# A change to a kernel

A Trainium2 kernel in raw Bass. Each change is traced through the code before it is run; then its result is given, and at the end why.

## The inputs

From the reference program:

~~~python
kernel_name = 'mk_adaln_ffn_d1_seqx_r8_489a11'
~~~

The reference program's inputs, by name, type and shape:

~~~text
x: float32 [8, 128, 256]
cond_2048: float32 [8, 256]
L0_cond_ada_w: float32 [256, 1536]
L0_cond_ada_b: float32 [1536]
L0_cond_qkv_w: float32 [256, 6144]
L0_cond_qkv_b: float32 [6144]
L0_cond_out_w: float32 [2048, 256]
L0_cond_out_b: float32 [256]
L0_cond_ffn_w1: float32 [256, 1024]
L0_cond_ffn_b1: float32 [1024]
L0_cond_ffn_w2: float32 [1024, 256]
L0_cond_ffn_b2: float32 [256]
L0_ffn_W_fc: float32 [1024, 256]
L0_ffn_W_proj: float32 [256, 1024]
~~~

## The kernel

This version passes the check below. Parts that the changes do not touch are left out, as marked.

~~~python
from contextlib import ExitStack
import concourse.bass as bass
from concourse import mybir
F32 = mybir.dt.float32
F32R = mybir.dt.float32r
BF16 = mybir.dt.bfloat16
ALU = mybir.AluOpType
ACT = mybir.ActivationFunctionType
AX = mybir.AxisListType
P = 128
B = 8
D = 256
KD = D // P
H = 16
HG = 4
NG = H // HG
SQ = 4
NQ = B // SQ
TQ = SQ * P
HID = 1024
NC = HID // P
UG = NQ * HG
NU = NG * UG
GROUP = 64
SCALE = float(P) ** -0.5
# ... lines 26 to 29 left out
SHIFT1, SCALE1, GATE1, SHIFT2, SCALE2, GATE2 = (KD * n for n in range(6))
NA = 6 * KD
QB, KB, VB = NA, NA + H, NA + 2 * H
# ... lines 33 to 35 left out
NBIAS = F2B + KD
BQ, BK, BV, BS, BO, BY = 0, 1, 2, 3, 4, 6
def adaln_block(nc, x, cond, ada_w, ada_b, qkv_w, qkv_b, out_w, out_b, ffn_w1, ffn_b1, ffn_w2, ffn_b2,
                w_fc, w_proj, out):
    ctx = ExitStack()
    with ctx:
        def sb(name, shape, dt=F32):
            return ctx.enter_context(nc.sbuf_tensor(name, shape, dt))
        def sem(name):
            return ctx.enter_context(nc.semaphore(name))
# ... lines 46 to 48 left out
        xfull = sb("xfull", [P, KD, TQ])
        x_hi = sb("x_hi", [P, KD, B * P], F32R)
        x_lo = sb("x_lo", [P, KD, B * P], F32R)
        raw_qk = sb("raw_qk", [P, 2 * KD, HG * P])
# ... lines 53 to 55 left out
        wqk_hi = sb("wqk_hi", [P, 2 * KD, HG * P], F32R)
        wqk_lo = sb("wqk_lo", [P, 2 * KD, HG * P], F32R)
        wv_hi = sb("wv_hi", [P, KD, HG * P], F32R)
        wv_lo = sb("wv_lo", [P, KD, HG * P], F32R)
# ... lines 60 to 76 stand in the diff
        o_hi = sb("o_hi", [P, TQ], F32R)
        o_lo = sb("o_lo", [P, TQ], F32R)
        negmax = sb("negmax", [P, 2, SQ])
        nbias = sb("nbias", [P, 2, SQ])
        rowsum = sb("rowsum", [P, 2, SQ])
# ... lines 82 to 94 left out
        bias = sb("bias", [P, NBIAS])
# ... lines 96 to 112 left out
        ada_w2 = xr[:, :, :].rearrange("p (k a) d -> p k (a d)", k=KD)
# ... lines 114 to 118 left out
        w1_chunks, wv_chunks, wo_chunks = (
            tuple(t.rearrange("p (c t) -> p c t", t=TQ) for t in (hi, lo)) for hi, lo in (
# ... lines 121 to 126 stand in the diff
        cond_in, arow_in, bias_in, ada1_in, ada2_in = (
            sem(n) for n in ("cond_in", "arow_in", "bias_in", "ada1_in", "ada2_in"))
        x_in = [sem(f"x{n}_in") for n in range(NQ)]
        wqk0_in = sem("wqk0_in")
        wqk_in, wv_in, wo_in, tern_in = sem("wqk_in"), sem("wv_in"), sem("wo_in"), sem("tern_in")
# ... lines 132 to 137 left out
        mod_a, mod_d, xs_hi, xs_lo = sem("mod_a"), sem("mod_d"), sem("xs_hi"), sem("xs_lo")
        x01_hi, xn0_done, xt0_done = sem("x01_hi"), sem("xn0_done"), sem("xt0_done")
        wqk_h, wqk_l, wv_h, wv_l, wo_h, wo_l = (
            sem(n) for n in ("wqk_h", "wqk_l", "wv_h", "wv_l", "wo_h", "wo_l"))
# ... lines 142 to 149 stand in the diff
            sem(n) for n in ("t_cast", "t_summed", "t_scaled", "t_thrd", "t_cmp", "t_q", "t_done"))
        gated, gt_mm, xr_done, xrt_mm, xrT_done = (
            sem(n) for n in ("gated", "gt_mm", "xr_done", "xrt_mm", "xrT_done"))
# ... lines 153 to 158 left out
        ones_set, root_done, rms_done, eps_set = sem("ones_set"), sem("root_done"), sem("rms_done"), sem("eps_set")
        block = ctx.enter_context(nc.Block())
        qkv_v = qkv_w.rearrange("(k p) (s g n) -> g s p k n", p=P, s=3, g=NG)
        out_v = out_w.rearrange("(g a p) d -> g p a d", g=NG, a=HG)
# ... lines 163 to 183 stand in the diff
            return (o2_hi, o2_lo) if isinstance(i, int) and i == NU - 2 else (o_hi, o_lo)
# ... lines 185 to 191 left out
        def _(sp):
# ... lines 193 to 240 left out
        def _(pool):
# ... lines 242 to 246 left out
            def lo_part(lo, raw, hi, hi_sem, count, lo_sem):
                pool.wait_ge(hi_sem, count)
                nc.gpsimd.tensor_tensor(lo, raw, hi.bitcast(F32), ALU.subtract).then_inc(lo_sem, 1)
            def wv_lo_part(k, count):
                lo_part(wv_lo[:, k, :], raw_v[:, k, :], wv_hi[:, k, :], wv_h, count, wv_l)
            def wqk_lo_part(a, count):
                s = slice(a * P, (a + 1) * P)
                lo_part(wqk_lo[:, :, s], raw_qk[:, :, s], wqk_hi[:, :, s], wqk_h, count, wqk_l)
# ... lines 255 to 279 left out
            def ternary_values(G):
                pool.wait_ge(t_q, G + 1)
                dst = t_w[:, G, :] if isinstance(G, int) else t_w[:, bass.ds(G, 1), :].rearrange("p g n -> p (g n)")
# ... lines 283 to 293 stand in the diff
                if last:
                    for n in W1_AT.get(j, ()):
                        w1_lo_part(n)
                    if j == 5:
                        ternary_signs(G)
                    if j == 6:
                        ternary_values(G)
                        rstd_of(2)
# ... lines 302 to 315 stand in the diff
            pool.wait_ge(xs_lo, KD)
            for k in range(KD):
                wv_lo_part(k, k + 1)
            wqk_lo_part(1, 2)
# ... lines 320 to 329 stand in the diff
                    if j == 1:
# ... lines 331 to 338 left out
        def _(act):
            def hi_part(hi, raw, hi_sem):
                nc.scalar.activation(hi, raw, ACT.Copy).then_inc(hi_sem, 1)
# ... lines 342 to 344 left out
            def wqk_hi_part(a, loaded, loads=wqk_in):
                act.wait_ge(loads, loaded)
                hi_part(wqk_hi[:, :, a * P:(a + 1) * P], raw_qk[:, :, a * P:(a + 1) * P], wqk_h)
            def wo_hi_part(n, loaded):
# ... lines 349 to 355 stand in the diff
                if e >= 1:
                    act.wait_ge(xs_lo, KD * e)
                for s in range(SQ):
                    b = quad * SQ + s
# ... lines 360 to 370 stand in the diff
            def biased_hi(hi, psum, at, ready, count, hi_sem):
                act.wait_ge(ready, count)
                act.nop(nofuse=True)
# ... lines 374 to 382 stand in the diff
                return (G, j - 1) if j else (G - 1, UG - 1)
            def copy_xrT(quad, src):
# ... lines 385 to 388 left out
            def w2_hi_part(n):
                act.wait_ge(w2_in, 16 * (n // 2 + 1))
                hi_part(w2_hi[:, n * TQ:(n + 1) * TQ], raw_w2[:, n % 2 * TQ:(n % 2 + 1) * TQ], w2_h)
# ... lines 392 to 428 stand in the diff
                        nc.scalar.activation(t_bf[:, :], t_raw[:, :, :].rearrange("p a b -> p (a b)"), ACT.Copy).then_inc(t_cast, 1)
                    if j in W2_AT and j != UG - 1:
                        w2_hi_part(W2_AT[j])
                    for n in W1_AT.get(j, ()):
# ... lines 433 to 444 stand in the diff
            nc.scalar.activation(bias[:, 0:NA], bank[6][:, 0:NA], ACT.Copy).then_inc(small_cp, 1)
            wqk_hi_part(0, 32, wqk0_in)
            modulate(0, SHIFT1, SCALE1, bank[0:2])
            for k in range(KD):
                wkeep_v(k, 16)
# ... lines 450 to 469 stand in the diff
            nc.scalar.activation(scratch[:, :], neg_half[:, :], ACT.Gelu)
            o_hi_part(NG - 1, UG - 1)
# ... lines 472 to 551 left out
        def _(dve):
# ... lines 553 to 564 left out
            def normalise(e, src):
# ... lines 566 to 575 left out
                for s in range(SQ):
                    n = e * SQ + s
                    m = nc.vector.tensor_scalar(xn_e[:, s, :], src[:, quad * SQ + s, :], mv[:, n, 0:1], rstd[:, n:n + 1],
                                                ALU.subtract, ALU.mult)
                    if e == 0 and s < SQ - 1:
# ... lines 581 to 587 stand in the diff
                if e:
                    dve.wait_ge(xs_lo, KD * e)
                for s in range(SQ):
                    b = quad * SQ + s
# ... lines 592 to 598 stand in the diff
                    between()
                dve.wait_ge(mod_d, e + 1)
# ... lines 601 to 613 stand in the diff
                    dve.wait_ge(xs_hi, count + k)
                    x_lo_part(quad, k)
            def plain_lo(lo, psum, hi, ready, count, lo_sem):
                dve.wait_ge(ready, count)
                nc.vector.tensor_tensor(lo, psum, hi.bitcast(F32), ALU.subtract).then_inc(lo_sem, 1)
# ... lines 619 to 627 stand in the diff
                nc.vector.scalar_tensor_tensor(out=lo[:, :], in0=bank[BO][:, :], scalar=bias[:, bass.ds(HG * G + VB + j % HG, 1)],
                                               in1=hi[:, :].bitcast(F32), op0=ALU.add, op1=ALU.subtract).then_inc(o_l, 1)
            def before(G, j, n):
                return (G, j - n) if j >= n else (G - 1, UG + j - n)
# ... lines 632 to 660 left out
            def ternary_compare(G, sign):
                dve.wait_ge(t_thrd, G + 1)
                w = t_bf[:, :].rearrange("p (s c) -> p s c", c=GROUP)
                dst = (t_up if sign > 0 else t_dn)[:, :].rearrange("p (s c) -> p s c", c=GROUP)
                nc.vector.scalar_tensor_tensor(out=dst, in0=w, scalar=float(sign), in1=t_thr[:, :].unsqueeze(2).broadcast_to([P, NS, GROUP]),
                                               op0=ALU.mult, op1=ALU.is_gt).then_inc(t_cmp, 1)
            def add_residual(quad):
                dve.wait_ge(gt_mm, quad + 1)
                for n in range(2):
                    s = slice(quad * SQ + 2 * n, quad * SQ + 2 * n + 2)
# ... lines 671 to 679 stand in the diff
                dve.wait_ge(s_mm, i + 1)
                nc.vector.tensor_reduce(negmax[:, j % 2, :], bank[BS][:, :].rearrange("p (s t) -> p s t", s=SQ),
# ... lines 682 to 688 stand in the diff
                if last and j == UG - 2:
                    add_residual(0)
                if last and j == UG - 1:
# ... lines 692 to 713 stand in the diff
            def ada_part(n, c0, c1, s0, src):
# ... lines 715 to 719 left out
                nc.vector.tensor_scalar(ada[:, s0:s0 + KD, :], ada[:, s0:s0 + KD, :], 1.0, None, ALU.add).then_inc(ada_ready, 1)
            ada_part(0, 0, GATE1, SCALE1, bank[5])
            modulate(0, SHIFT1, SCALE1, bank[0:2])
# ... lines 723 to 738 stand in the diff
            def h_lo_part(quad, c):
# ... lines 740 to 856 left out
        @block.tensor
# ... lines 858 to 894 stand in the diff
            def pv(G, j):
                a, quad = j % HG, j // HG
                pe.wait_ge(p_done, UG * G + j + 1)
                if isinstance(G, int) and UG * G + j == NU - 2:
                    pe.wait_ge(o_l, NU - 2)
                pe.wait_ge(v_done, UG * G + SQ * (quad + 1))
                for s in range(SQ):
# ... lines 902 to 952 stand in the diff
            pe.wait_ge(ident_set, 1)
# ... lines 954 to 960 left out
            def ada_product(c0, c1, w, dst):
                at = 0 if w is ada_w1 else GATE1
                for c in range(c0, c1):
                    for k in range(KD):
                        m = nc.tensor.matmul(dst[:, c * B:(c + 1) * B], w[:, k, (c - at) * P:(c - at + 1) * P],
                                             condT[:, k, :], start=k == 0, stop=k == KD - 1)
                m.then_inc(ada_mm, 1)
# ... lines 968 to 1013 left out
            nc.tensor.transpose(bank[4][:, 0:NBIAS - NA], brow, ident[0:NBIAS - NA, 0:NBIAS - NA]).then_inc(small_t, 1)
# ... lines 1015 to 1022 stand in the diff
            pe.wait_ge(mod_a, 2)
            pe.wait_ge(mod_d, 2)
            pe.wait_ge(ada2_in, 16)
# ... lines 1026 to 1039 stand in the diff
                    for c in range(KD):
# ... lines 1041 to 1048 left out
                m.then_inc(xrt_mm, 1)
# ... lines 1050 to 1057 stand in the diff
                if n >= 2:
# ... lines 1059 to 1215 left out
~~~

## The check

Each version is built for the chip and then run in the instruction-level simulator with its race detector on. The run must end, and the outputs must be finite and agree with the reference within bounds. A version can fail by a data race, a semaphore race, a deadlock, NaN or inf, wrong values, a read of memory that it has not written, or a refusal by the build. The simulator fills memory that was never written with NaN and refuses most reads of bytes that still belong to an earlier tile.

## Change 1, to the kernel above

~~~diff
--- before.py
+++ after.py
@@ -60,17 +60,27 @@
         wo_hi = sb("wo_hi", [P, HG, D], F32R)
         wo_lo = sb("wo_lo", [P, HG, D], F32R)
         w1_hi = sb("w1_hi", [P, KD * HID], F32R)
+        w1_lo_at = nc.sbuf_base
         w1_lo = sb("w1_lo", [P, KD * HID], F32R)
+        xc = nc.alloc_sbuf_tensor_at("xc", [P, 4, TQ], F32, offset=w1_lo_at)
         w2_hi = sb("w2_hi", [P, NC * D], F32R)
+        w2_lo_at = nc.sbuf_base
         w2_lo = sb("w2_lo", [P, NC * D], F32R)
+        ws = nc.alloc_sbuf_tensor_at("ws", [P, 4, HG * P], F32, offset=w2_lo_at)
         hid_at = nc.sbuf_base
         hid_hi = sb("hid_hi", [P, NC, TQ], F32R)
         hid_lo = sb("hid_lo", [P, NC, TQ], F32R)
         vals = nc.alloc_sbuf_tensor_at("vals", [P, B, HG * P], F32, offset=hid_at)
-        xn1 = nc.alloc_sbuf_tensor_at("xn1", [P, SQ, D], F32, offset=hid_at + NC * TQ * 4)
+        pairs_at = hid_at + NC * TQ * 4
+        q1T = nc.alloc_sbuf_tensor_at("q1T", [P, HG, TQ], F32, offset=pairs_at)
+        k1T = nc.alloc_sbuf_tensor_at("k1T", [P, HG, TQ], F32, offset=pairs_at + HG * TQ * 4)
+        xn1 = nc.alloc_sbuf_tensor_at("xn1", [P, SQ, D], F32, offset=pairs_at)
+        xq0 = nc.alloc_sbuf_tensor_at("xq0", [P, KD, TQ], F32, offset=pairs_at + 2 * TQ * 4)
         qT = sb("qT", [P, TQ])
         kT = sb("kT", [P, TQ])
+        o2_at = nc.sbuf_base
         o2_hi = sb("o2_hi", [P, TQ], F32R)
+        u3 = nc.alloc_sbuf_tensor_at("u3", [P, TQ], F32, offset=o2_at)
         o2_lo = sb("o2_lo", [P, TQ], F32R)
         prob = sb("prob", [P, 2, SQ, P])
         probT = sb("probT", [P, SQ, P])
@@ -121,6 +131,9 @@
                 (w1_hi[:, :], w1_lo[:, :]),
                 (wv_hi[:, :, :].rearrange("p a b -> p (a b)"), wv_lo[:, :, :].rearrange("p a b -> p (a b)")),
                 (wo_hi[:, :, :].rearrange("p a b -> p (a b)"), wo_lo[:, :, :].rearrange("p a b -> p (a b)"))))
+        xc_hi, xc_lo = (t[:, :].rearrange("p (c t) -> p c t", c=4) for t in (w1_hi, w1_lo))
+        ws_hi, ws_lo = (t[:, :].rearrange("p (c t) -> p c t", c=4) for t in (w2_hi, w2_lo))
+        p1, u2 = xfull[:, 0, :], xfull[:, 1, :]
         w1T = wqk_hi[:, :, :].rearrange("p a b -> p (a b)")
         w2T = wqk_lo[:, :, :].rearrange("p a b -> p (a b)")
         bank = [ctx.enter_context(nc.psum_tensor(f"bank{n}", [P, TQ], F32)) for n in range(8)]
@@ -142,8 +155,12 @@
         w1_h, w1_l, w2_h, w2_l = (sem(n) for n in ("w1_h", "w1_l", "w2_h", "w2_l"))
         q_mm, k_mm, s_mm, t_mm, v_mm, pv_mm, out_mm = (
             sem(n) for n in ("q_mm", "k_mm", "s_mm", "t_mm", "v_mm", "pv_mm", "out_mm"))
-        q_done, k_done, exp_done, p_done, v_done, o_h, o_l = (
-            sem(n) for n in ("q_done", "k_done", "exp_done", "p_done", "v_done", "o_h", "o_l"))
+        exp_done, p_done, v_done, o_h, o_l = (sem(n) for n in ("exp_done", "p_done", "v_done", "o_h", "o_l"))
+        q0_done, k0_done, q1_done, k1_done = (sem(n) for n in ("q0_done", "k0_done", "q1_done", "k1_done"))
+        p1_mm, p2_mm, p3_mm, p4_mm, p5_mm, p6_mm, p7_mm = (sem(f"p{n}_mm") for n in range(1, 8))
+        p1_cp, u2_cp, u3_cp = sem("p1_cp"), sem("u2_cp"), sem("u3_cp")
+        xc_raw, xc_h, xc_l = sem("xc_raw"), sem("xc_h"), sem("xc_l")
+        ws_raw, ws_h, ws_l = sem("ws_raw"), sem("ws_h"), sem("ws_l")
         max_done, nb_done, rinv_done, y_acc = (sem(n) for n in ("max_done", "nb_done", "rinv_done", "y_acc"))
         norm_done = sem("norm_done")
         t_cast, t_summed, t_scaled, t_thrd, t_cmp, t_q, t_done = (
@@ -163,21 +180,27 @@
         w2_v = ffn_w2.rearrange("(n c p) d -> n p c d", n=2, p=P)
         fc_v = w_fc.rearrange("(g n p) d -> g p n d", g=NG, p=P)
         proj_v = w_proj.rearrange("(m p) (g c) -> g p m c", p=P, g=NG)
-        V_AT = {1: (4, 5), 2: (6, 7), 5: (0, 1), 6: (2, 3)}
+        BE = BO + 1
+        PAIR_AT = {4: 0, 0: 1, 1: 2, 2: 3}
+        V_AT = {3: ((4, BQ), (5, BK), (6, BE), (7, BQ)), 5: ((0, BQ), (1, BK)), 6: ((2, BQ),), 7: ((3, BK),)}
+        V_LAST = {3: ((4, BQ), (5, BK)), 4: ((6, BE),), 5: ((7, BE),)}
+        WQK_AT = {3: 0, 5: 1, 7: 2, 0: 3}
         W1_AT = {3: (0, 1), 4: (2, 3)}
         W2_AT = {2: 0, 3: 1, 6: 2, 7: 3}
         ON_SCALAR = (3, 5)
         Y3 = (2, 3, 4, 5, 7, 2, 3, 6)
         V_FIRST = (BV, BO, BO + 1, BY)
-        def v_count(G, j, n):
-            return UG * G + SQ + 2 * {1: 0, 2: 1, 5: 2, 6: 3}[j] + n + 1
-        def group_units(G, js, last=False):
+        def v_count(G, b):
+            return UG * G + (b + 1 if b >= SQ else UG + b + 1)
+        def group_units(G, js):
             for j in js:
-                g, jj = (G, j) if j < UG else (G + 1, j - UG)
-                vs = V_AT.get(jj, ())
-                if last and jj in (5, 6):
-                    vs = ()
-                yield g, jj, vs, not (last and jj == UG - 1)
+                yield (G, j) if j < UG else (G + 1, j - UG)
+        def pair_head(G, j):
+            return (G + 1, 0) if j == 4 else (G, PAIR_AT[j])
+        def head(G, a):
+            return HG * G + a
+        def pair(G, a):
+            return HG * G + a - 1
         def cols(quad, s=None):
             return slice(quad * TQ, (quad + 1) * TQ) if s is None else slice((quad * SQ + s) * P, (quad * SQ + s + 1) * P)
         def head_output(i):
@@ -283,11 +306,33 @@
                 nc.gpsimd.tensor_tensor(dst.rearrange("p (s c) -> p s c", c=GROUP),
                                         t_up[:, :].rearrange("p (s c) -> p s c", c=GROUP),
                                         t_scale[:, :].unsqueeze(2).broadcast_to([P, NS, GROUP]), ALU.mult).then_inc(t_done, 1)
+            def weight_sums(G, a0=0):
+                n = 4 * G
+                s = slice(a0 * P, HG * P)
+                raw = ws
+                pool.wait_ge(wqk_in, 32 * G + 32)
+                nc.gpsimd.tensor_tensor(raw[:, 0, s], raw_qk[:, 2, s], raw_qk[:, 3, s], ALU.add).then_inc(ws_raw, 1)
+                nc.gpsimd.tensor_tensor(raw[:, 2, s], raw_qk[:, 0, s], raw_qk[:, 2, s], ALU.subtract).then_inc(ws_raw, 1)
+                pool.wait_ge(ws_raw, n + 1)
+                nc.gpsimd.tensor_tensor(raw[:, 1, s], raw[:, 0, s], raw_qk[:, 0, s], ALU.subtract).then_inc(ws_raw, 1)
+                pool.wait_ge(ws_raw, n + 3)
+                nc.gpsimd.tensor_tensor(raw[:, 3, s], raw_qk[:, 1, s], raw[:, 1, s], ALU.subtract).then_inc(ws_raw, 1)
+            def ws_lo_part(G, a):
+                s = slice(a * P, (a + 1) * P)
+                lo_part(ws_lo[:, :, s], ws[:, :, s], ws_hi[:, :, s], ws_h, pair(G, a), ws_l)
             def unit(G, j, last=False):
+                if j == 3 and not last:
+                    pool.wait_ge(p3_mm, pair(G, 3))
+                    weight_sums(G + 1)
                 normalise(UG * G + j, j)
                 if j == 0:
                     wqk_lo_part(3, HG * G + 4)
+                    if not isinstance(G, int):
+                        ws_lo_part(G, 3)
                 if j == 1:
+                    if isinstance(G, int):
+                        ws_lo_part(0, 2)
+                        ws_lo_part(0, 3)
                     wo_lo_part(0, 2 * G + 1)
                 if j == 2:
                     wo_lo_part(1, 2 * G + 2)
@@ -302,14 +347,12 @@
                     for n in {2: (0,), 3: (1,), 7: (2, 3)}.get(j, ()):
                         w2_lo_part(n)
                     return
-                if j == 3:
+                if j == 4:
                     for k in range(KD):
                         wv_lo_part(k, KD * G + KD + k + 1)
-                if j == 5:
-                    wqk_lo_part(0, HG * G + HG + 1)
-                    wqk_lo_part(1, HG * G + HG + 2)
-                if j == 6:
-                    wqk_lo_part(2, HG * G + HG + 3)
+                if j in (3, 5, 7):
+                    wqk_lo_part(WQK_AT[j], HG * G + HG + WQK_AT[j] + 1)
+                    ws_lo_part(G + 1, WQK_AT[j])
             rstd_of(0)
             pool.wait_ge(xn_done, 1)
             wqk_lo_part(0, 1)
@@ -320,10 +363,11 @@
             rstd_of(1)
             pool.wait_ge(xn_done, 2)
             wqk_lo_part(2, 3)
+            weight_sums(0, a0=2)
             for j in range(2):
                 unit(0, j)
             with pool.Fori(0, NG - 1) as G:
-                for g, j, _, _ in group_units(G, range(2, UG + 2)):
+                for g, j in group_units(G, range(2, UG + 2)):
                     unit(g, j)
                     if j == 0:
                         ternary_signs(G)
@@ -349,7 +393,7 @@
                 act.wait_ge(wo_in, loaded)
                 hi_part(wo_hi[:, 2 * n:2 * n + 2, :], raw_o[:, 2 * n:2 * n + 2, :], wo_h)
             def modulate(e, shift, scale, src):
-                quad = e % NQ
+                quad, xf = e % NQ, xfull if e else xq0
                 if e:
                     act.wait_ge(xt_done, e)
                 act.wait_ge(ada_ready, 1 if e < NQ else 2)
@@ -360,11 +404,11 @@
                     if e == 0:
                         act.wait_ge(xt0_done, s // 2 + 1)
                         src = bank[6:8] if s > 1 else (bank[BV], bank[BO])
-                    m = nc.scalar.activation(xfull[:, 0, s * P:(s + 1) * P], src[0][:, s * P:(s + 1) * P], ACT.Identity,
+                    m = nc.scalar.activation(xf[:, 0, s * P:(s + 1) * P], src[0][:, s * P:(s + 1) * P], ACT.Identity,
                                              bias=ada[:, shift, b:b + 1], scale=ada[:, scale, b:b + 1])
                 m.then_inc(mod_a, 1)
                 act.wait_ge(mod_a, e + 1)
-                hi_part(x_hi[:, 0, cols(quad)], xfull[:, 0, :], xs_hi)
+                hi_part(x_hi[:, 0, cols(quad)], xf[:, 0, :], xs_hi)
                 if e:
                     act.wait_ge(mod_d, e + 1)
                     hi_part(x_hi[:, 1, cols(quad)], xfull[:, 1, :], xs_hi)
@@ -374,9 +418,36 @@
                 nc.scalar.activation(hi, psum, ACT.Identity, bias=bias[:, bass.ds(at, 1)]).then_inc(hi_sem, 1)
             def keep_v(b, count, src=BV):
                 act.wait_ge(v_mm, count)
+                act.nop(nofuse=True)
                 nc.scalar.activation(vals[:, b, :], bank[src][:, :], ACT.Copy).then_inc(v_done, 1)
-            def keep_q(G, j):
-                biased_hi(qT[:, :], bank[BQ][:, :], HG * G + QB + j % HG, q_mm, UG * G + j + 1, q_done)
+            def keep_k0(a, count):
+                biased_hi(kT[:, :], bank[BK][:, :], (HG * (NG - 1) if a == HG - 1 else 0) + KB + a, k_mm, count, k0_done)
+            def copy_p1(G, a):
+                act.wait_ge(p1_mm, pair(G, a))
+                act.nop(nofuse=True)
+                nc.scalar.activation(p1, bank[BQ][:, :], ACT.Copy).then_inc(p1_cp, 1)
+            def copy_u2(G, a):
+                act.wait_ge(p6_mm, pair(G, a))
+                act.nop(nofuse=True)
+                nc.scalar.activation(u2, bank[BQ][:, :], ACT.Copy).then_inc(u2_cp, 1)
+            def copy_u3(G, a):
+                act.wait_ge(p7_mm, pair(G, a))
+                act.nop(nofuse=True)
+                nc.scalar.activation(u3[:, :], bank[BQ][:, :], ACT.Copy).then_inc(u3_cp, 1)
+            def pair_k0(G, a):
+                biased_hi(kT[:, :], bank[BQ][:, :], HG * G + KB + a, p4_mm, pair(G, a), k0_done)
+            def ws_hi_part(G, a):
+                s = slice(a * P, (a + 1) * P)
+                act.wait_ge(ws_raw, 4 * G + 4)
+                act.nop(nofuse=True)
+                hi_part(ws_hi[:, :, s], ws[:, :, s], ws_h)
+            def exps(i, j, seqs):
+                for s in seqs:
+                    e = nc.scalar.activation(prob[:, j % 2, s, :], bank[BS][:, s * P:(s + 1) * P], ACT.Exp,
+                                             bias=nbias[:, j % 2, s:s + 1], scale=SCALE,
+                                             accum_out=rowsum[:, j % 2, s:s + 1])
+                if SQ - 1 in seqs:
+                    e.then_inc(exp_done, 1)
             def o_hi_part(G, j):
                 biased_hi(head_output(UG * G + j)[0][:, :], bank[BO][:, :], HG * G + VB + j % HG, pv_mm, UG * G + j + 1, o_h)
             def before(G, j):
@@ -392,37 +463,49 @@
             def keep_p(i):
                 act.wait_ge(t_mm, i + 1)
                 nc.scalar.activation(probT[:, :, :].rearrange("p s t -> p (s t)"), bank[BV][:, :], ACT.Copy).then_inc(p_done, 1)
-            def unit(G, j, vs, more, last=False):
+            def unit(G, j, last=False):
                 i = UG * G + j
+                pair_unit = j in PAIR_AT and not last
                 if last and j >= UG - 2:
                     keep_p(i - 1)
+                if pair_unit:
+                    copy_p1(*pair_head(G, j))
                 act.wait_ge(nb_done, i + 1)
-                for s in range(SQ):
-                    e = nc.scalar.activation(prob[:, j % 2, s, :], bank[BS][:, s * P:(s + 1) * P], ACT.Exp,
-                                             bias=nbias[:, j % 2, s:s + 1], scale=SCALE,
-                                             accum_out=rowsum[:, j % 2, s:s + 1])
-                e.then_inc(exp_done, 1)
-                if more:
-                    G1, j1 = (G, j + 1) if j < UG - 1 else (G + 1, 0)
-                    keep_q(G1, j1)
+                exps(i, j, range(2))
+                if pair_unit:
+                    copy_u2(*pair_head(G, j))
+                exps(i, j, range(2, SQ))
+                if pair_unit:
+                    copy_u3(*pair_head(G, j))
+                if last and j == 2:
+                    keep_k0(HG - 1, 5)
                 if j == 0:
                     wqk_hi_part(3, 32 * G + 32)
                 if j == 1:
                     wo_hi_part(0, 16 * G + 16)
                 if j == 2:
                     wo_hi_part(1, 16 * G + 16)
+                if pair_unit:
+                    pair_k0(*pair_head(G, j))
+                vs = (V_LAST if last else V_AT).get(j, ())
+                for n, (b, src) in enumerate(vs):
+                    if n == len(vs) // 2:
+                        o_hi_part(*before(G, j))
+                    keep_v(b, v_count(G, b), src)
+                if not vs:
+                    o_hi_part(*before(G, j))
+                if j == 0:
+                    ws_hi_part(G, 3)
                 if not last:
                     if j == 2:
                         act.wait_ge(tern_in, 32 * G + 32)
                         nc.scalar.activation(t_bf[:, :], t_raw[:, :, :].rearrange("p a b -> p (a b)"), ACT.Copy).then_inc(t_cast, 1)
-                    if j == 3:
+                    if j == 4:
                         for k in range(KD):
                             wkeep_v(k, 16 * G + 32)
-                    if j == 5:
-                        wqk_hi_part(0, 32 * G + 64)
-                        wqk_hi_part(1, 32 * G + 64)
-                    if j == 6:
-                        wqk_hi_part(2, 32 * G + 64)
+                    if j in (3, 5, 7):
+                        wqk_hi_part(WQK_AT[j], 32 * G + 64)
+                        ws_hi_part(G + 1, WQK_AT[j])
                 else:
                     if j == 2:
                         act.wait_ge(tern_in, 32 * NG)
@@ -433,12 +516,6 @@
                         act.wait_ge(w1_in, 16)
                         s = slice(n * TQ, (n + 1) * TQ)
                         hi_part(w1_hi[:, s], raw_w1[:, s], w1_h)
-                if vs:
-                    keep_v(vs[0], v_count(G, j, 0))
-                if not (isinstance(i, int) and i == 0):
-                    o_hi_part(*before(G, j))
-                if vs:
-                    keep_v(vs[1], v_count(G, j, 1), BQ)
             act.wait_ge(small_t, 1)
             nc.scalar.activation(condT[:, :, :], bank[7][:, 0:KD * B].rearrange("p (k b) -> p k b", k=KD), ACT.Copy).then_inc(small_cp, 1)
             act.wait_ge(small_t, 2)
@@ -450,20 +527,35 @@
             act.wait_ge(small_t, 3)
             nc.scalar.activation(bias[:, NA:NBIAS], bank[4][:, 0:NBIAS - NA], ACT.Copy).then_inc(small_cp, 1)
             act.wait_ge(small_cp, 3)
-            keep_q(0, 0)
             wqk_hi_part(1, 32)
+            keep_k0(0, 1)
             wqk_hi_part(2, 32)
             keep_v(0, 1)
-            unit(0, 0, (), True)
+            act.wait_ge(nb_done, 1)
+            exps(0, 0, range(SQ))
+            keep_k0(1, 2)
+            wqk_hi_part(3, 32)
             modulate(1, SHIFT1, SCALE1, bank[6:8])
             for b in range(1, SQ):
                 keep_v(b, b + 1, V_FIRST[b])
-            unit(0, 1, V_AT[1], True)
+            act.wait_ge(nb_done, 2)
+            exps(1, 1, range(SQ))
+            for n in range(2):
+                act.wait_ge(xc_raw, 4)
+                hi_part(xc_hi[:, 2 * n:2 * n + 2, :], xc[:, 2 * n:2 * n + 2, :], xc_h)
+            ws_hi_part(0, 2)
+            ws_hi_part(0, 3)
+            o_hi_part(0, 0)
+            wo_hi_part(0, 16)
+            copy_p1(0, 2)
+            copy_u2(0, 2)
+            copy_u3(0, 2)
+            pair_k0(0, 2)
             with act.Fori(0, NG - 1) as G:
-                for g, j, vs, more in group_units(G, range(2, UG + 2)):
-                    unit(g, j, vs, more)
-            for g, j, vs, more in group_units(NG - 1, range(2, UG), last=True):
-                unit(g, j, vs, more, last=True)
+                for g, j in group_units(G, range(2, UG + 2)):
+                    unit(g, j)
+            for j in range(2, UG):
+                unit(NG - 1, j, last=True)
             modulate(2, SHIFT2, SCALE2, bank[0:2])
             keep_p(NU - 1)
             act.wait_ge(half_set, 1)
@@ -581,7 +673,7 @@
                         m.then_inc(xn0_done, 1)
                 m.then_inc(xn_done, 1)
             def modulate(e, shift, scale, src, between=None):
-                quad = e % NQ
+                quad, xf = e % NQ, xfull if e else xq0
                 if e:
                     dve.wait_ge(xt_done, e)
                 dve.wait_ge(ada_ready, 1 if e < NQ else 2)
@@ -592,7 +684,7 @@
                     if e == 0:
                         dve.wait_ge(xt0_done, s // 2 + 1)
                         src = bank[6:8] if s > 1 else (bank[BV], bank[BO])
-                    m = nc.vector.tensor_scalar(xfull[:, 1, s * P:(s + 1) * P], src[1][:, s * P:(s + 1) * P],
+                    m = nc.vector.tensor_scalar(xf[:, 1, s * P:(s + 1) * P], src[1][:, s * P:(s + 1) * P],
                                                 ada[:, scale + 1, b:b + 1], ada[:, shift + 1, b:b + 1], ALU.mult, ALU.add)
                 m.then_inc(mod_d, 1)
                 if between:
@@ -601,13 +693,13 @@
                 if e:
                     split_lo(quad, KD * e)
                 else:
-                    nc.vector.tensor_copy(x_hi[:, 1, cols(quad)], xfull[:, 1, :]).then_inc(x01_hi, 1)
+                    nc.vector.tensor_copy(x_hi[:, 1, cols(quad)], xf[:, 1, :]).then_inc(x01_hi, 1)
                     dve.wait_ge(x01_hi, 1)
-                    x_lo_part(quad, 1)
+                    x_lo_part(quad, 1, xf)
                     dve.wait_ge(xs_hi, 1)
-                    x_lo_part(quad, 0)
-            def x_lo_part(quad, k):
-                nc.vector.tensor_tensor(x_lo[:, k, cols(quad)], xfull[:, k, :], x_hi[:, k, cols(quad)].bitcast(F32),
+                    x_lo_part(quad, 0, xf)
+            def x_lo_part(quad, k, xf=xfull):
+                nc.vector.tensor_tensor(x_lo[:, k, cols(quad)], xf[:, k, :], x_hi[:, k, cols(quad)].bitcast(F32),
                                         ALU.subtract).then_inc(xs_lo, 1)
             def split_lo(quad, count):
                 for k in range(KD):
@@ -619,9 +711,44 @@
             def keep_p(i):
                 dve.wait_ge(t_mm, i + 1)
                 nc.vector.tensor_copy(probT[:, :, :].rearrange("p s t -> p (s t)"), bank[BV][:, :]).then_inc(p_done, 1)
-            def keep_k(G, j):
-                dve.wait_ge(k_mm, UG * G + j + 1)
-                nc.vector.tensor_scalar(kT[:, :], bank[BK][:, :], bias[:, bass.ds(HG * G + KB + j % HG, 1)], None, ALU.add).then_inc(k_done, 1)
+            def biased(dst, src, at, done):
+                nc.vector.tensor_scalar(dst, src, bias[:, at:at + 1], None, ALU.add).then_inc(done, 1)
+            def keep_q0(a, G, count):
+                dve.wait_ge(q_mm, count)
+                biased(qT[:, :], bank[BQ][:, :], HG * G + QB + a, q0_done)
+            def keep_qk1(a, G, count, q_src, k_src):
+                dve.wait_ge(q_mm, count)
+                biased(q1T[:, a, :], bank[q_src][:, :], HG * G + QB + a, q1_done)
+                dve.wait_ge(k_mm, count)
+                biased(k1T[:, a, :], bank[k_src][:, :], HG * G + KB + a, k1_done)
+            def joined(dst, src, at, part, done):
+                nc.vector.scalar_tensor_tensor(out=dst, in0=src, scalar=bias[:, bass.ds(at, 1)], in1=part,
+                                               op0=ALU.add, op1=ALU.add).then_inc(done, 1)
+            def pair_q0(G, a):
+                dve.wait_ge(p1_cp, pair(G, a))
+                dve.wait_ge(p2_mm, pair(G, a))
+                joined(qT[:, :], bank[BK][:, :], HG * G + QB + a, p1, q0_done)
+            def pair_k1(G, a):
+                dve.wait_ge(u3_cp, pair(G, a))
+                dve.wait_ge(p5_mm, pair(G, a))
+                joined(k1T[:, a, :], bank[BE][:, :], HG * G + KB + a, u3[:, :], k1_done)
+            def pair_q1(G, a):
+                dve.wait_ge(p3_mm, pair(G, a))
+                joined(q1T[:, a, :], bank[BE][:, :], HG * G + QB + a, u2, q1_done)
+            def x_sums():
+                raw = xc
+                nc.vector.tensor_tensor(raw[:, 0, :], xfull[:, 0, :], xq0[:, 0, :], ALU.subtract).then_inc(xc_raw, 1)
+                nc.vector.tensor_tensor(raw[:, 2, :], xfull[:, 1, :], xfull[:, 0, :], ALU.subtract).then_inc(xc_raw, 1)
+                dve.wait_ge(xc_raw, 1)
+                nc.vector.tensor_tensor(raw[:, 1, :], xfull[:, 1, :], raw[:, 0, :], ALU.subtract).then_inc(xc_raw, 1)
+                dve.wait_ge(xc_raw, 3)
+                nc.vector.tensor_tensor(raw[:, 3, :], xq0[:, 1, :], raw[:, 1, :], ALU.subtract).then_inc(xc_raw, 1)
+            def x_sums_lo():
+                for n in range(2):
+                    c = slice(2 * n, 2 * n + 2)
+                    dve.wait_ge(xc_h, n + 1)
+                    nc.vector.tensor_tensor(xc_lo[:, c, :], xc[:, c, :], xc_hi[:, c, :].bitcast(F32),
+                                            ALU.subtract).then_inc(xc_l, 1)
             def o_lo_part(G, j):
                 hi, lo = head_output(UG * G + j)
                 dve.wait_ge(o_h, UG * G + j + 1)
@@ -671,9 +798,10 @@
                     m = nc.vector.tensor_tensor(xr[:, s, :].rearrange("p s d -> p (s d)"), bank[BO + 1 - n][:, :],
                                                 xt[:, s, :].rearrange("p s d -> p (s d)"), ALU.add)
                 m.then_inc(xr_done, 1)
-            def unit(G, j, vs, more, last=False):
+            def unit(G, j, last=False):
                 i = UG * G + j
-                first = isinstance(i, int) and i == 0
+                first, second = (isinstance(i, int) and i == n for n in range(2))
+                pair_unit = j in PAIR_AT and not last and not first and not second
                 end = last and j >= UG - 2
                 if end:
                     o_lo_part(*before(G, j, 2))
@@ -682,7 +810,7 @@
                                         axis=AX.X, op=ALU.max, negate=True).then_inc(max_done, 1)
                 dve.wait_ge(max_done, i + 1)
                 nc.vector.tensor_scalar(nbias[:, j % 2, :], negmax[:, j % 2, :], SCALE, None, ALU.mult).then_inc(nb_done, 1)
-                if (not isinstance(i, int) or i >= 2) and not end:
+                if not first and not second and not end:
                     o_lo_part(*before(G, j, 2))
                 if not first and not end:
                     keep_p(i - 1)
@@ -692,22 +820,31 @@
                     normalise(2, xr)
                 if first:
                     normalise(1, xt)
+                if pair_unit:
+                    pair_q0(*pair_head(G, j))
                 dve.wait_ge(exp_done, i + 1)
                 nc.vector.reciprocal(rinv[:, j % 2, :], rowsum[:, j % 2, :]).then_inc(rinv_done, 1)
-                if more:
-                    G1, j1 = (G, j + 1) if j < UG - 1 else (G + 1, 0)
-                    keep_k(G1, j1)
+                if pair_unit:
+                    pair_k1(*pair_head(G, j))
+                if first:
+                    keep_q0(1, 0, 2)
+                if last and j == 2:
+                    keep_q0(HG - 1, NG - 1, 5)
+                if last and j == UG - 2:
+                    keep_qk1(HG - 1, NG - 1, 6, BQ, BK)
                 if j == 5:
                     accumulate(i - 2, G, 0, last)
-                if j == 1 and not (isinstance(G, int) and G == 0):
+                if j == 1 and not second:
                     accumulate(i - 2, G - 1, 1)
                 if last and j == UG - 2:
                     dve.wait_ge(xr_done, 1)
                     stats_of(2, xr)
                 if j == (2 if last else 3):
                     ternary_scale(G, free=last)
-                if j in ((3, 4) if last else (4, 7)):
-                    ternary_compare(G, -1 if j == (4 if last else 7) else 1)
+                if j in (3, 4):
+                    ternary_compare(G, 1 if j == 3 else -1)
+                if pair_unit:
+                    pair_q1(*pair_head(G, j))
             dve.wait_ge(x_in[0], 16)
             stats_of(0, xt)
             normalise(0, xt)
@@ -723,16 +860,23 @@
             dve.wait_ge(x_in[1], 16)
             stats_of(1, xt)
             dve.wait_ge(small_cp, 3)
-            keep_k(0, 0)
-            unit(0, 0, (), True)
+            keep_q0(0, 0, 1)
+            unit(0, 0)
             modulate(1, SHIFT1, SCALE1, bank[6:8])
-            unit(0, 1, V_AT[1], True)
+            x_sums()
+            unit(0, 1)
+            keep_qk1(0, 0, 3, BQ, BK)
+            keep_qk1(1, 0, 4, BE, BY)
+            x_sums_lo()
+            pair_q0(0, 2)
+            pair_k1(0, 2)
             ada_part(1, GATE1, NA, SCALE2, bank[7])
+            pair_q1(0, 2)
             with dve.Fori(0, NG - 1) as G:
-                for g, j, vs, more in group_units(G, range(2, UG + 2)):
-                    unit(g, j, vs, more)
-            for g, j, vs, more in group_units(NG - 1, range(2, UG), last=True):
-                unit(g, j, vs, more, last=True)
+                for g, j in group_units(G, range(2, UG + 2)):
+                    unit(g, j)
+            for j in range(2, UG):
+                unit(NG - 1, j, last=True)
             o_lo_part(NG - 1, UG - 2)
             modulate(2, SHIFT2, SCALE2, bank[0:2])
             o_lo_part(NG - 1, UG - 1)
@@ -858,37 +1002,66 @@
         def _(pe):
             def split_mm(dst, terms, start=True, stop=True):
                 for n, (ah, al, bh, bl) in enumerate(terms):
-                    nc.tensor.matmul(dst, ah, bh, start=start and n == 0, stop=False)
-                    nc.tensor.matmul(dst, ah, bl, start=False, stop=False)
-                    m = nc.tensor.matmul(dst, al, bh, start=False, stop=stop and n == len(terms) - 1)
+                    nc.tensor.matmul(dst, ah, bh, start=start and n == 0, stop=False, skip_group_check=True)
+                    nc.tensor.matmul(dst, ah, bl, start=False, stop=False, skip_group_check=True)
+                    m = nc.tensor.matmul(dst, al, bh, start=False, stop=stop and n == len(terms) - 1, skip_group_check=True)
                 return m
             def project(dst, qk, a, quad):
                 return split_mm(dst[:, :], [(wqk_hi[:, qk * KD + k, a * P:(a + 1) * P], wqk_lo[:, qk * KD + k, a * P:(a + 1) * P],
                                              x_hi[:, k, cols(quad)], x_lo[:, k, cols(quad)]) for k in range(KD)])
-            def qk_products(G, j, between=None):
-                a, quad = j % HG, j // HG
+            def qk_products(a, G, quad, banks=(BQ, BK), between=None):
                 pe.wait_ge(wqk_l, HG * G + a + 1)
-                project(bank[BQ], 0, a, quad).then_inc(q_mm, 1)
+                project(bank[banks[0]], 0, a, quad).then_inc(q_mm, 1)
                 if between:
                     between()
-                project(bank[BK], 1, a, quad).then_inc(k_mm, 1)
+                project(bank[banks[1]], 1, a, quad).then_inc(k_mm, 1)
+            def product(dst, w, n, a, x, c, start=False):
+                s = slice(a * P, (a + 1) * P)
+                wh, wl = ((wqk_hi, wqk_lo), (ws_hi, ws_lo))[w == "sum"]
+                if x == "sum":
+                    bh, bl = xc_hi[:, c, :], xc_lo[:, c, :]
+                else:
+                    bh, bl = x_hi[:, c[0], cols(c[1])], x_lo[:, c[0], cols(c[1])]
+                return split_mm(bank[dst][:, :], [(wh[:, n, s], wl[:, n, s], bh, bl)], start=start)
+            def pair_p1(G, a):
+                pe.wait_ge(wqk_l, head(G, a) + 1)
+                pe.wait_ge(q1_done, head(G, a))
+                pe.wait_ge(k1_done, head(G, a))
+                product(BQ, "raw", 0, a, "raw", (0, 0), start=True).then_inc(p1_mm, 1)
+            def pair_p2(G, a):
+                product(BK, "raw", 1, a, "raw", (1, 0), start=True).then_inc(p2_mm, 1)
+            def pair_p6(G, a):
+                pe.wait_ge(ws_l, pair(G, a))
+                pe.wait_ge(p1_cp, pair(G, a))
+                product(BQ, "sum", 1, a, "sum", 1).then_inc(p6_mm, 1)
+            def pair_p5(G, a):
+                product(BE, "sum", 0, a, "sum", 0, start=True).then_inc(p5_mm, 1)
+            def pair_p7(G, a):
+                pe.wait_ge(u2_cp, pair(G, a))
+                product(BQ, "sum", 2, a, "sum", 2).then_inc(p7_mm, 1)
+            def pair_p4(G, a):
+                pe.wait_ge(u3_cp, pair(G, a))
+                product(BQ, "raw", 3, a, "sum", 3).then_inc(p4_mm, 1)
+            def pair_p3(G, a):
+                pe.wait_ge(k1_done, head(G, a) + 1)
+                product(BE, "sum", 3, a, "raw", (1, 1)).then_inc(p3_mm, 1)
             def v_block(G, b, dst=BV):
                 pe.wait_ge(wv_l, KD * G + KD)
                 split_mm(bank[dst][:, :], [(x_hi[:, k, b * P:(b + 1) * P], x_lo[:, k, b * P:(b + 1) * P],
                                            wv_hi[:, k, :], wv_lo[:, k, :]) for k in range(KD)]).then_inc(v_mm, 1)
-            def scores(i, first):
-                pe.wait_ge(q_done, i + 1)
-                pe.wait_ge(k_done, i + 1)
-                if not first:
-                    pe.wait_ge(exp_done, i)
+            def scores(G, j):
+                a, quad = j % HG, j // HG
+                q, k = (q1T[:, a, :], k1T[:, a, :]) if quad else (qT[:, :], kT[:, :])
+                pe.wait_ge(q1_done if quad else q0_done, head(G, a) + 1)
+                pe.wait_ge(k1_done if quad else k0_done, head(G, a) + 1)
+                if not (isinstance(G, int) and UG * G + j == 0):
+                    pe.wait_ge(exp_done, UG * G + j)
                 for s in range(SQ):
                     t = slice(s * P, (s + 1) * P)
-                    m = nc.tensor.matmul(bank[BS][:, t], qT[:, t], kT[:, t], start=True, stop=True)
+                    m = nc.tensor.matmul(bank[BS][:, t], q[:, t], k[:, t], start=True, stop=True)
                 m.then_inc(s_mm, 1)
-            def transpose_p(i, j, blocks=None):
+            def transpose_p(i, j):
                 pe.wait_ge(norm_done, i + 1)
-                if blocks is not None:
-                    pe.wait_ge(v_done, blocks)
                 for s in range(SQ):
                     m = nc.tensor.transpose(bank[BV][:, s * P:(s + 1) * P], prob[:, j % 2, s, :], ident[:, :])
                 m.then_inc(t_mm, 1)
@@ -902,51 +1075,95 @@
                     b, h = quad * SQ + s, slice(a * P, (a + 1) * P)
                     m = nc.tensor.matmul(bank[BO][:, s * P:(s + 1) * P], vals[:, b, h], probT[:, s, :], start=True, stop=True)
                 m.then_inc(pv_mm, 1)
+            def out_half(G, j, c):
+                a, quad = j % HG, j // HG
+                if c == 0:
+                    pe.wait_ge(o_l, UG * G + j + 1)
+                    pe.wait_ge(wo_l, 2 * G + 1 + a // 2)
+                    if a == 0:
+                        pe.wait_ge(y_acc, NQ * G + quad + 1)
+                hi, lo = head_output(UG * G + j)
+                m = split_mm(bank[BY + c][:, :], [(wo_hi[:, a, c * P:(c + 1) * P], wo_lo[:, a, c * P:(c + 1) * P],
+                                                   hi[:, :], lo[:, :])], start=a == 0, stop=a == HG - 1)
+                if c == KD - 1:
+                    m.then_inc(out_mm, 1)
             def out_product(G, j):
-                a, quad = j % HG, j // HG
-                pe.wait_ge(o_l, UG * G + j + 1)
-                pe.wait_ge(wo_l, 2 * G + 1 + a // 2)
-                if a == 0:
-                    pe.wait_ge(y_acc, NQ * G + quad + 1)
-                hi, lo = head_output(UG * G + j)
                 for c in range(KD):
-                    m = split_mm(bank[BY + c][:, :], [(wo_hi[:, a, c * P:(c + 1) * P], wo_lo[:, a, c * P:(c + 1) * P],
-                                                       hi[:, :], lo[:, :])], start=a == 0, stop=a == HG - 1)
-                m.then_inc(out_mm, 1)
+                    out_half(G, j, c)
             def before(G, j, n):
                 return (G, j - n) if j >= n else (G - 1, UG + j - n)
-            def unit(G, j, vs, more, extra=None):
-                i = UG * G + j
-                known = isinstance(i, int)
-                blocks = UG * G + SQ + {2: 2, 3: 4, 6: 6, 7: 8}[j] if j in ((2, 3) if known and G == NG - 1 else (2, 3, 6, 7)) else None
-                scores(i, known and i == 0)
-                if not known or i >= 1:
-                    transpose_p(i - 1, (j - 1) % 2, None if blocks is None else blocks - 1)
-                if more:
-                    if blocks is not None:
-                        pe.wait_ge(v_done, blocks)
-                    qk_products(*((G, j + 1) if j < UG - 1 else (G + 1, 0)), between=extra)
-                if known and i == NU - 1:
-                    out_product(*before(G, j, 2))
-                    pv(*before(G, j, 1))
+            def pair_unit(G, j):
+                i, (g, a) = UG * G + j, pair_head(G, j)
+                scores(G, j)
+                if j == 4:
+                    pe.wait_ge(v_done, v_count(G, 7))
+                if j == 0:
+                    pe.wait_ge(v_done, v_count(G - 1, 3))
+                pair_p1(g, a)
+                transpose_p(i - 1, (j - 1) % 2)
+                pair_p2(g, a)
+                pair_p6(g, a)
+                pair_p5(g, a)
+                out_half(*before(G, j, 2), 0)
+                pair_p7(g, a)
+                out_half(*before(G, j, 2), 1)
+                pair_p4(g, a)
+                pv(*before(G, j, 1))
+                pair_p3(g, a)
+            def value_unit(G, j):
+                i, VG = UG * G + j, G if j == 3 else G + 1
+                scores(G, j)
+                transpose_p(i - 1, (j - 1) % 2)
+                if j == 3:
+                    pe.wait_ge(q1_done, head(G, 3) + 1)
+                if j == 5:
+                    pe.wait_ge(q0_done, head(G + 1, 0) + 1)
+                    pe.wait_ge(k0_done, head(G + 1, 0) + 1)
+                if j > 5:
+                    pe.wait_ge(v_done, v_count(G, j - 6))
+                first, *others = V_AT[j]
+                v_block(VG, *first)
+                out_product(*before(G, j, 2))
+                if j == 3:
+                    v_block(VG, *others.pop(0))
+                pv(*before(G, j, 1))
+                for b, dst in others:
+                    if b == 7:
+                        pe.wait_ge(v_done, v_count(G, 4))
+                    v_block(VG, b, dst)
+            def unit(G, j):
+                if j in PAIR_AT:
+                    pair_unit(G, j)
+                else:
+                    value_unit(G, j)
+            def last_unit(j, extra=None):
+                G, i = NG - 1, UG * (NG - 1) + j
+                scores(G, j)
+                transpose_p(i - 1, (j - 1) % 2)
+                if j == 2:
+                    qk_products(HG - 1, G, 0)
+                if j == 3:
+                    v_block(G, 4, BQ)
+                if j == 4:
+                    pe.wait_ge(q1_done, head(G, 2) + 1)
+                    v_block(G, 6, BE)
+                if j == 5:
+                    pe.wait_ge(v_done, v_count(G, 6))
+                    v_block(G, 7, BE)
+                if j == UG - 2:
+                    pe.wait_ge(v_done, v_count(G, 5))
+                    qk_products(HG - 1, G, 1, between=extra)
+                out_product(*before(G, j, 2))
+                if j == 3:
+                    v_block(G, 5, BK)
+                if j == UG - 2:
+                    pe.wait_ge(xr_done, 1)
+                pv(*before(G, j, 1))
+                if j == UG - 1:
                     transpose_x(2, bank[0:2])
                     pe.wait_ge(exp_done, NU)
                     transpose_xr(0, (bank[BO + 1], bank[BS]))
                     transpose_p(i, j % 2)
-                    return
-                VG = G + 1 if j in (5, 6) else G
-                if not known or i >= 2:
-                    out_product(*before(G, j, 2))
-                if vs:
-                    pe.wait_ge(p_done, i)
-                    v_block(VG, vs[0])
-                if extra:
-                    pe.wait_ge(xr_done, 1)
-                if not known or i >= 1:
-                    pv(*before(G, j, 1))
-                if vs:
-                    pe.wait_ge(q_done, i + 2)
-                    v_block(VG, vs[1], BQ)
             def keep_awake(n):
                 for _ in range(n):
                     nc.tensor.transpose(bank[BS][:, 0:P], ident[:, :], ident[:, :])
@@ -1015,8 +1232,8 @@
             project(bank[BK], 1, 0, 0).then_inc(k_mm, 1)
             first_values()
             pe.wait_ge(small_cp, 3)
-            scores(0, True)
-            qk_products(0, 1)
+            scores(0, 0)
+            qk_products(1, 0, 0)
             transpose_x(1, bank[6:8])
             v_block(0, 1, V_FIRST[1])
             v_block(0, 2, V_FIRST[2])
@@ -1026,14 +1243,27 @@
             ada_product(GATE1, GATE1 + 2, ada_w2, bank[7])
             v_block(0, 3, V_FIRST[3])
             ada_product(GATE1 + 2, GATE1 + 4, ada_w2, bank[7])
-            pe.wait_ge(v_done, 1)
-            unit(0, 1, V_AT[1], True)
-            for c in range(GATE1 + 4, NA, 2):
-                ada_product(c, c + 2, ada_w2, bank[7])
+            scores(0, 1)
+            transpose_p(0, 0)
+            pe.wait_ge(xs_lo, 2 * KD)
+            qk_products(0, 0, 1)
+            pv(0, 0)
+            qk_products(1, 0, 1, (BE, BY))
+            pe.wait_ge(xc_l, 2)
+            pe.wait_ge(ws_l, pair(0, 2))
+            pair_p1(0, 2)
+            pair_p2(0, 2)
+            pair_p5(0, 2)
+            pair_p6(0, 2)
+            ada_product(GATE1 + 4, GATE1 + 6, ada_w2, bank[7])
+            pair_p7(0, 2)
+            ada_product(GATE1 + 6, GATE1 + 8, ada_w2, bank[7])
+            pair_p4(0, 2)
+            pair_p3(0, 2)
             pe.wait_ge(ada_ready, 2)
             with pe.Fori(0, NG - 1) as G:
-                for g, j, vs, more in group_units(G, range(2, UG + 2)):
-                    unit(g, j, vs, more)
+                for g, j in group_units(G, range(2, UG + 2)):
+                    unit(g, j)
             def transpose_y(quad):
                 pe.wait_ge(gated, quad + 1)
                 for s in range(SQ):
@@ -1050,8 +1280,8 @@
             def transpose_y0():
                 pe.wait_ge(o_l, NU - 3)
                 transpose_y(0)
-            for g, j, vs, more in group_units(NG - 1, range(2, UG), last=True):
-                unit(g, j, vs, more, extra=transpose_y0 if j == UG - 2 else None)
+            for j in range(2, UG):
+                last_unit(j, extra=transpose_y0 if j == UG - 2 else None)
             out_product(NG - 1, UG - 2)
             def ffn1(quad, c):
                 n = NC * quad + c
~~~

### Trace

1. The hunks in order.
   - Buffers: `xc` over `w1_lo`, `ws` over `w2_lo`, `q1T`/`k1T`/`xq0` over `hid_lo`, `u3` over `o2_hi`; views `xc_hi`, `ws_hi`, `p1`, `u2`.
   - Semaphores: `q_done`/`k_done` become `q0/k0/q1/k1_done`; new `p1_mm`..`p7_mm`, `p1_cp`, `u2_cp`, `u3_cp`, `xc_*`, `ws_*`.
   - Tables: `PAIR_AT`, new `V_AT`, `V_LAST`, `WQK_AT`, `v_count(G, b)`.
   - Pool: `weight_sums`, `ws_lo_part`, moved weight splits.
   - ACT: copies of partial sums, `exps`, a new placing of `keep_v` and `o_hi_part`, new prologue.
   - DVE: `joined` sums, `x_sums`, new prologue.
   - PE: seven products per head, `pair_unit`, `value_unit`, `last_unit`, new prologue.

2. Is the algebra right? With A11, A12, A21, A22 = wqk slots 0..3, `ws` holds A21+A22, that minus A11, A11-A21, and A12 minus slot 1. `xc` holds B12-B11, B22 minus that, B22-B12, and B21 minus slot 1. BQ runs M1, +M6, +M7, +A22*(B21-T2), which is k of quad 0. BK plus `p1` is M1+M2, q of quad 0. BE=M5 plus `u3` is k of quad 1; BE+M3 plus `u2` is q of quad 1. This is Winograd's scheme and it holds.

3. Do partial reads of BQ break accumulation? `pair_p6` waits `p1_cp`, `pair_p7` waits `u2_cp`, `pair_p4` waits `u3_cp`. The Trainium skill's PSUM page allows a synchronised read in mid group and says last_mm has no effect. Of these products only those with `start=True` clear bits, and BQ, BK and BE each hold one group. BE's second product waits `k1_done`, after DVE's read.

4. Are the overlays ordered? `xn1` is 4 KiB at `pairs_at`, `xq0` the next 4 KiB, `q1T` both, `k1T` the next 8 KiB: 16 KiB, the size of `hid_lo`. `keep_qk1(0, ...)` writes over `xn1` after `modulate(1)` waited `xt_done`; `q1T` head 2 is written after `x_sums`, whose wait on `xc_raw` 1 covers its read of those bytes of `xq0`. `xc_lo` and `ws_lo` are subtracted in place over the raw sums after `xc_h` and `ws_h`. The next group's `weight_sums` waits `p3_mm >= pair(G, 3)`, so `ws_lo` is no longer read. `p1`, `u2`, `u3` are rewritten only after PE saw `q0_done`, `q1_done`, `k1_done` of the previous head.

5. Prologue. `scores(0,1)` waits `q0_done` and `k0_done` 2, so `qk_products(0, 0, 1)` may take BQ and BK. The removed `pe.wait_ge(v_done, 1)` guarded BV: `transpose_p(0, 0)` waits `norm_done` 1, behind `exp_done` 1, which ACT reaches after `keep_v(0, 1)`. BE and BY are free because `pv(0, 0)` waits `v_done` 4. The remaining ada products are still two calls, columns 8..10 and 10..12. The first pair waits `xc_l` 2 and `ws_l` 1, both served without the pair's results. The left-out parts of `ada_part` and `normalise` are untouched.

6. Middle trip, say G=1. Value counts: blocks 4..7 in unit 3 reach 8G+5..8G+8 = 13..16; blocks 0, 1 in unit 5 reach 17, 18; 2 in unit 6 is 19; 3 in unit 7 is 20. `v_count(1, 0)` = 17 and `v_count(1, 7)` = 16 agree. In ACT unit 3, `len(vs) // 2` = 2: keep 4, keep 5, `o_hi_part(G, 2)`, keep 6, keep 7. PE's unit 3 issues block 4, out, block 5, `pv(G, 2)`, then 6 and 7. `pv(G, 2)` is quad 0 and needs only 8G+4 = 12. No cycle.

7. Unit 6 of the loop has one value block, so `len(vs) // 2` = 0 and ACT runs `o_hi_part(G, 5)` before `keep_v(2)`. PE's `pv(G, 5)` needs `v_done` 8G+8, already reached in unit 3. This order closes there, but only because the count was met earlier. The same placing in the last group needs its own count.

8. Last group, G=3. After the loop over G=0,1,2, `v_done` is 4 + 3*8 = 28. `V_LAST = {3: ((4, BQ), (5, BK)), 4: ((6, BE),), 5: ((7, BE),)}`.
   - Unit 3: ACT keeps 4 (29), then `o_hi_part(3, 2)`, then keeps 5 (30). PE: block 4, out, block 5, `pv(3, 2)`, needing 28. Proceeds.
   - Unit 4: ACT runs `o_hi_part(3, 3)` first, then keeps 6 (31). PE: block 6, out, `pv(3, 3)`, quad 0, needing 28. Proceeds.
   - Unit 5: `vs = ((7, BE),)`, `len(vs) // 2` = 0, so at n = 0 ACT enters `o_hi_part(*before(G, j))` = `o_hi_part(3, 4)`, which waits `pv_mm >= 24 + 4 + 1 = 29`, before `keep_v(7, 32, BE)`.

9. Can `pv_mm` reach 29 without `keep_v(7)`? The 29th increment is `pv(3, 4)`, in `last_unit(5)` after `v_block(G, 7, BE)` and `out_product(3, 3)`. There quad = 4 // 4 = 1, and `pe.wait_ge(v_done, UG * G + SQ * (quad + 1))` asks for 24 + 8 = 32. `v_done` stands at 31; the 32nd increment is exactly `keep_v(7)`, behind ACT's wait on `pv_mm` 29. In the printed code only `keep_v` raises `v_done`. PE waits for ACT and ACT for PE on every schedule.

10. Could another order save it? ACT's queue is in order and its wait precedes the copy. PE's wait precedes the matmuls of `pv(3, 4)`, and no other call increments `pv_mm`. The wait `v_done >= v_count(G, 6)` = 31 before block 7 is met, so both engines do reach the cycle.

11. Remaining places. `w2_hi_part` in the last unit 2 follows `keep_k0(HG - 1, 5)`, whose product PE issues after the last pair, so the `ws_hi` bytes are free. The direct head-3 products at units 2 and 6 have counts q_mm 5 and 6, matching four earlier ones.

12. Weighing: overlays, bank hand-overs and algebra closed on the printed lines. The cycle between `o_hi_part(3, 4)` and `pv(3, 4)` is certain on every schedule, with `v_done` stuck at 31 and `pv_mm` at 28. The forecast is a hang in unit 5 of the last group.

Verdict before the run: it deadlocks (chance of passing: 3 in 100).

### Result

The version deadlocked.

~~~text
DeadlockException: Deadlock detected!
simulate(): machine quiescent with 44 timeline(s) still parked — deadlock:
  core 0 I-140: parked on SemWait { wait: SyncWait { sync_type: semaphore, id: 216, ant_name: Some("fin"), wait_mode: sem_ge_imm, wait_value: Some(1), wait_reg: None }, receive_overhead_ns: 0 }
  core 0 I-1531: parked on SemWait { wait: SyncWait { sync_type: semaphore, id: 156, ant_name: Some("o_h"), wait_mode: sem_ge_imm, wait_value: Some(29), wait_reg: None }, receive_overhead_ns: 7 }
  core 0 I-2697: parked on SemWait { wait: SyncWait { sync_type: semaphore, id: 155, ant_name: Some("v_done"), wait_mode: sem_ge_imm, wait_value: Some(32), wait_reg: None }, receive_overhead_ns: 29 }
[cut]
~~~

## Trying a fix

Steps 8 and 9 found it: the cut message shows I-1531 awaiting `o_h` 29, the downstream half that `o_hi_part(3, 4)` never signals, and I-2697 awaiting `v_done` 32 in `pv(3, 4)`. The repair must run a lone `keep_v` before `o_hi_part`, keeping the two- and four-block orders.

~~~diff
--- before.py
+++ after.py
@@ -490,7 +490,7 @@
                 vs = (V_LAST if last else V_AT).get(j, ())
                 for n, (b, src) in enumerate(vs):
-                    if n == len(vs) // 2:
+                    keep_v(b, v_count(G, b), src)
+                    if n == (len(vs) - 1) // 2:
                         o_hi_part(*before(G, j))
-                    keep_v(b, v_count(G, b), src)
                 if not vs:
                     o_hi_part(*before(G, j))
~~~

In the last unit 5, block 7 is issued before `pv(3, 4)`, so `keep_v(7)` can raise `v_done` to 32 first. Four blocks still split after the second and two after the first. Loop units 6 and 7 and last unit 4 also change order, but PE issues their lone block before `pv`, so no cycle forms. The remaining risk is a fault hidden in the untested tail, where left-out lines reuse the overlaid buffers. Chance of passing: 84 in 100.

The patched version passed the check.

The run confirms that a lone `keep_v` ahead of `o_hi_part` ends the deadlock, and that the tail hides no other fault this check finds; the patched version was not run on a chip. The patch cures the fault and keeps the change's pair scheme. It gives up the `o_hi_part`-first order in loop units 6 and 7 and in unit 4 of the last group too, where no cycle needed mending; no run tested those reorderings alone.

## Why change 1 failed

The deciding rule is the code's wait counts plus in-order issue: an engine must not wait for an increment that depends on one it issues later itself. The Trainium skill's TensorE page calls ScalarE strict FIFO, so a chip would hang too. Before the change, `keep_v(vs[0], ...)` stood ahead of `o_hi_part`, `V_AT` kept blocks 6 and 7 in unit 2, and units 5 and 6 of the last group had none.

The trace in hindsight. Step 9 decided it, and steps 8 and 10 supply the counts and the order on both engines. The message confirms the wait on `v_done`, and the one on `o_h` as its consequence; it does not print `pv_mm`. The patched version supports the closings of the overlays, Winograd sums and bank hand-overs in the simulator only.

To carry over. When value blocks are redistributed over units, recount the last group by itself: a one-element list makes `len(vs) // 2` zero, so check that the wait placed first does not need the increment that the same engine issues after it.
